# Key-projection split into three bf16 parts: the residual step is divided between the scalar and pool engines, and the first head's maximum stream starts one stage later

A Trainium2 kernel in raw Bass, reviewed for correctness before it was run.

## The reference

~~~python
import numpy as np
import jax
import jax.numpy as jnp
def _softmax(x, axis=-1):
    return jax.nn.softmax(x, axis=axis)
def _gelu(x):
    return jax.nn.gelu(x, approximate=True)
def _silu(x):
    return jax.nn.silu(x)
def _sigmoid(x):
    return jax.nn.sigmoid(x)
def _layernorm(x, axis=-1, eps=1e-05):
    m = jnp.mean(x, axis=axis, keepdims=True)
    v = jnp.var(x, axis=axis, keepdims=True)
    return (x - m) / jnp.sqrt(v + eps)
def _scatter_add(tgt, idx, src, axis=0):
    return tgt.at[idx].add(src)
def _segment_sum(src, seg, n):
    return jax.ops.segment_sum(src, seg, n)
kernel_name = 'mk_xattn_ffn_d1_seqx_r8_882644'
def setup_inputs(seed: int=0):
    np.random.seed(seed)
    _w = jnp.asarray
    def _rec_inputs():
        import jax
        import jax.numpy as jnp
        _rk = jax.random.key(seed)
        x = -0.0003929 + 0.9999 * jax.random.normal(jax.random.fold_in(_rk, 1), (1, 1024, 128), jnp.float32)
        _lenS = 1024 - jax.random.randint(jax.random.fold_in(_rk, 7), (1,), 0, max(1, 1024 // 4) + 1, jnp.int32)
        _lenS2 = 6404 - jax.random.randint(jax.random.fold_in(_rk, 8), (1,), 0, max(1, 6404 // 4) + 1, jnp.int32)
        _ctx_768P = jax.random.normal(jax.random.fold_in(_rk, 11), (1, 16, 96), jnp.float32)
        _ctx_768c = jax.random.dirichlet(jax.random.fold_in(_rk, 511), 0.3 * jnp.ones((16,), jnp.float32), (1, 6404))
        _ctx_768t = jnp.einsum('bsk,bkd->bsd', _ctx_768c, _ctx_768P)
        _ctx_768t = _ctx_768t * jax.lax.rsqrt(jnp.mean(jnp.square(_ctx_768t)) + 1e-12) * 0.953939
        ctx_768 = -0.000630117 + 0.999904 * (_ctx_768t + 0.3 * jax.random.normal(jax.random.fold_in(_rk, 611), (1, 6404, 96), jnp.float32))
        return (x, ctx_768)
    x, ctx_768 = _rec_inputs()
    def _L0_xattn_setup():
        import jax, jax.numpy as jnp
        import numpy as np
        NUM_HEAD = 16
        LN_EPS = 1e-05
        def _layernorm(x, g, b):
            m = jnp.mean(x, axis=-1, keepdims=True)
            v = jnp.var(x, axis=-1, keepdims=True)
            return (x - m) * jax.lax.rsqrt(v + LN_EPS) * g + b
        B, T, N, D, L = (32, 64, 77, 128, 96)
        ks = jax.random.split(jax.random.key(seed), 6)
        s = 0.02
        return {'x': jax.random.normal(ks[0], (B, T, D), jnp.float32), 'xf': jax.random.normal(ks[1], (B, N, L), jnp.float32), 'q_w': jax.random.normal(ks[2], (D, D), jnp.float32) * s, 'q_b': jnp.zeros((D,), jnp.float32), 'k_w': jax.random.normal(ks[3], (L, D), jnp.float32) * s, 'k_b': jnp.zeros((D,), jnp.float32), 'v_w': jax.random.normal(ks[4], (L, D), jnp.float32) * s, 'v_b': jnp.zeros((D,), jnp.float32), 'ln_g': jnp.ones((D,), jnp.float32), 'ln_b': jnp.zeros((D,), jnp.float32), 'tln_g': jnp.ones((L,), jnp.float32), 'tln_b': jnp.zeros((L,), jnp.float32)}
    _L0_xattn_all = _L0_xattn_setup()
    _L0_xattn_in = {k: v for k, v in _L0_xattn_all.items() if k in ('q_w', 'q_b', 'k_w', 'k_b', 'v_w', 'v_b', 'ln_g', 'ln_b', 'tln_g', 'tln_b')}
    del _L0_xattn_all
    def _L0_ffn_setup():
        import jax, jax.numpy as jnp
        import numpy as np
        B, S, D, F, E, R, K = (1, 64, 128, 512, 8, 16, 2)
        SCALING = 32.0 / 16.0
        EPS = 1e-06
        def _forward(x, norm_w, w1, w3, w2, gate_w, a1, b1, a3, b3, a2, b2):
            Bq, Sq, Dq = x.shape
            nx = x * jax.lax.rsqrt(jnp.mean(x * x, axis=-1, keepdims=True) + EPS) * norm_w
            t = nx.reshape(-1, Dq)
            probs = jax.nn.softmax(t @ gate_w.T, axis=-1)
            topw, topi = jax.lax.top_k(probs, K)
            topw = topw / jnp.sum(topw, axis=-1, keepdims=True)
            weights = jnp.sum(jax.nn.one_hot(topi, E, dtype=t.dtype) * topw[..., None], axis=1)
            base1 = t @ w1.T
            base3 = t @ w3.T
            h1 = base1[None] + SCALING * jnp.einsum('etr,efr->etf', jnp.einsum('td,erd->etr', t, a1), b1)
            h3 = base3[None] + SCALING * jnp.einsum('etr,efr->etf', jnp.einsum('td,erd->etr', t, a3), b3)
            act = jax.nn.silu(h1) * h3
            out_e = jnp.einsum('etf,df->etd', act, w2) + SCALING * jnp.einsum('etr,edr->etd', jnp.einsum('etf,erf->etr', act, a2), b2)
            out = jnp.einsum('te,etd->td', weights, out_e)
            return out.reshape(Bq, Sq, Dq)
        key = jax.random.key(seed)
        ks = jax.random.split(key, 12)
        w = lambda k, shape: jax.random.normal(k, shape, dtype=jnp.float32) * 0.02
        return {'x': jax.random.normal(ks[0], (B, S, D), dtype=jnp.float32), 'norm_w': jnp.ones((D,), jnp.float32), 'w1': w(ks[1], (F, D)), 'w3': w(ks[2], (F, D)), 'w2': w(ks[3], (D, F)), 'gate_w': w(ks[4], (E, D)), 'a1': w(ks[5], (E, R, D)), 'b1': w(ks[6], (E, F, R)), 'a3': w(ks[7], (E, R, D)), 'b3': w(ks[8], (E, F, R)), 'a2': w(ks[9], (E, R, F)), 'b2': w(ks[10], (E, D, R))}
    _L0_ffn_all = _L0_ffn_setup()
    _L0_ffn_in = {k: v for k, v in _L0_ffn_all.items() if k in ('norm_w', 'w1', 'w3', 'w2', 'gate_w', 'a1', 'b1', 'a3', 'b3', 'a2', 'b2')}
    del _L0_ffn_all
    return {'x': x, 'ctx_768': ctx_768, 'L0_xattn_q_w': _L0_xattn_in['q_w'], 'L0_xattn_q_b': _L0_xattn_in['q_b'], 'L0_xattn_k_w': _L0_xattn_in['k_w'], 'L0_xattn_k_b': _L0_xattn_in['k_b'], 'L0_xattn_v_w': _L0_xattn_in['v_w'], 'L0_xattn_v_b': _L0_xattn_in['v_b'], 'L0_xattn_ln_g': _L0_xattn_in['ln_g'], 'L0_xattn_ln_b': _L0_xattn_in['ln_b'], 'L0_xattn_tln_g': _L0_xattn_in['tln_g'], 'L0_xattn_tln_b': _L0_xattn_in['tln_b'], 'L0_ffn_norm_w': _L0_ffn_in['norm_w'], 'L0_ffn_w1': _L0_ffn_in['w1'], 'L0_ffn_w3': _L0_ffn_in['w3'], 'L0_ffn_w2': _L0_ffn_in['w2'], 'L0_ffn_gate_w': _L0_ffn_in['gate_w'], 'L0_ffn_a1': _L0_ffn_in['a1'], 'L0_ffn_b1': _L0_ffn_in['b1'], 'L0_ffn_a3': _L0_ffn_in['a3'], 'L0_ffn_b3': _L0_ffn_in['b3'], 'L0_ffn_a2': _L0_ffn_in['a2'], 'L0_ffn_b2': _L0_ffn_in['b2']}
def reference(x, ctx_768, L0_xattn_q_w, L0_xattn_q_b, L0_xattn_k_w, L0_xattn_k_b, L0_xattn_v_w, L0_xattn_v_b, L0_xattn_ln_g, L0_xattn_ln_b, L0_xattn_tln_g, L0_xattn_tln_b, L0_ffn_norm_w, L0_ffn_w1, L0_ffn_w3, L0_ffn_w2, L0_ffn_gate_w, L0_ffn_a1, L0_ffn_b1, L0_ffn_a3, L0_ffn_b3, L0_ffn_a2, L0_ffn_b2):
    import jax
    import jax.numpy as jnp
    def _L0_xattn_ref(x, xf, q_w, q_b, k_w, k_b, v_w, v_b, ln_g, ln_b, tln_g, tln_b):
        import jax, jax.numpy as jnp
        import numpy as np
        NUM_HEAD = 16
        LN_EPS = 1e-05
        def _layernorm(x, g, b):
            m = jnp.mean(x, axis=-1, keepdims=True)
            v = jnp.var(x, axis=-1, keepdims=True)
            return (x - m) * jax.lax.rsqrt(v + LN_EPS) * g + b
        B, T, D = x.shape
        N = xf.shape[1]
        H = NUM_HEAD
        dh = D // H
        xn = _layernorm(x, ln_g, ln_b)
        xfn = _layernorm(xf, tln_g, tln_b)
        q = (xn @ q_w + q_b).reshape(B, T, H, dh)
        k = (xfn @ k_w + k_b).reshape(B, N, H, dh)
        v = (xfn @ v_w + v_b).reshape(B, N, H, dh)
        att = jnp.einsum('bthd,bnhd->btnh', q, k) / np.float32(np.sqrt(dh))
        w = jax.nn.softmax(att, axis=2)
        y = jnp.einsum('btnh,bnhd->bthd', w, v).reshape(B, T, D)
        return y
    def _L0_ffn_ref(x, norm_w, w1, w3, w2, gate_w, a1, b1, a3, b3, a2, b2):
        import jax, jax.numpy as jnp
        import numpy as np
        B, S, D, F, E, R, K = (1, 64, 128, 512, 8, 16, 2)
        SCALING = 32.0 / 16.0
        EPS = 1e-06
        def _forward(x, norm_w, w1, w3, w2, gate_w, a1, b1, a3, b3, a2, b2):
            Bq, Sq, Dq = x.shape
            nx = x * jax.lax.rsqrt(jnp.mean(x * x, axis=-1, keepdims=True) + EPS) * norm_w
            t = nx.reshape(-1, Dq)
            probs = jax.nn.softmax(t @ gate_w.T, axis=-1)
            topw, topi = jax.lax.top_k(probs, K)
            topw = topw / jnp.sum(topw, axis=-1, keepdims=True)
            weights = jnp.sum(jax.nn.one_hot(topi, E, dtype=t.dtype) * topw[..., None], axis=1)
            base1 = t @ w1.T
            base3 = t @ w3.T
            h1 = base1[None] + SCALING * jnp.einsum('etr,efr->etf', jnp.einsum('td,erd->etr', t, a1), b1)
            h3 = base3[None] + SCALING * jnp.einsum('etr,efr->etf', jnp.einsum('td,erd->etr', t, a3), b3)
            act = jax.nn.silu(h1) * h3
            out_e = jnp.einsum('etf,df->etd', act, w2) + SCALING * jnp.einsum('etr,edr->etd', jnp.einsum('etf,erf->etr', act, a2), b2)
            out = jnp.einsum('te,etd->td', weights, out_e)
            return out.reshape(Bq, Sq, Dq)
        return _forward(x, norm_w, w1, w3, w2, gate_w, a1, b1, a3, b3, a2, b2)
    x = x + _L0_xattn_ref(_layernorm(x, axis=-1), ctx_768, L0_xattn_q_w, L0_xattn_q_b, L0_xattn_k_w, L0_xattn_k_b, L0_xattn_v_w, L0_xattn_v_b, L0_xattn_ln_g, L0_xattn_ln_b, L0_xattn_tln_g, L0_xattn_tln_b)
    x = x + _L0_ffn_ref(_layernorm(x, axis=-1), L0_ffn_norm_w, L0_ffn_w1, L0_ffn_w3, L0_ffn_w2, L0_ffn_gate_w, L0_ffn_a1, L0_ffn_b1, L0_ffn_a3, L0_ffn_b3, L0_ffn_a2, L0_ffn_b2)
    return x
_drawn_inputs = setup_inputs
def setup_inputs(seed=0):
    import zlib
    import numpy as np
    out = dict(_drawn_inputs(seed))
    spreads = {'L0_xattn_q_b': (0.0, 0.8),
     'L0_xattn_k_b': (0.0, 0.8),
     'L0_xattn_v_b': (0.0, 0.1),
     'L0_xattn_ln_g': (1.0, 0.6),
     'L0_xattn_ln_b': (0.0, 0.8),
     'L0_xattn_tln_g': (1.0, 0.6),
     'L0_xattn_tln_b': (0.0, 0.39),
     'L0_ffn_norm_w': (1.0, 0.6)}
    factors = {'L0_xattn_q_w': 8.0,
     'L0_xattn_k_w': 8.0,
     'L0_ffn_w1': 3.978,
     'L0_ffn_w3': 3.64,
     'L0_ffn_w2': 3.641,
     'L0_ffn_gate_w': 8.0,
     'L0_ffn_a1': 8.0,
     'L0_ffn_b1': 8.0,
     'L0_ffn_a3': 8.0,
     'L0_ffn_b3': 8.0,
     'L0_ffn_a2': 8.0,
     'L0_ffn_b2': 8.0}
    for name, (base, spread) in spreads.items():
        noise = np.random.default_rng([zlib.crc32(name.encode()), seed]).standard_normal(out[name].shape)
        drawn = base * np.exp(spread * noise) if base else spread * noise
        out[name] = jnp.asarray(drawn.astype(out[name].dtype))
    for name, factor in factors.items():
        out[name] = (out[name] * factor).astype(out[name].dtype)
    return out
~~~

## The kernel before

This version passed the check below.

Parts that the change does not touch are left out, as marked.

~~~python
import numpy as np
import concourse.bass as bass
from concourse import mybir
from contextlib import ExitStack
def xattn_ffn(nc, x, ctx_in, q_w, q_b, k_w, k_b, v_w, v_b, ln_g, ln_b, tln_g, tln_b,
              norm_w, w1, w3, w2, gate_w, a1, b1, a3, b3, a2, b2, out):
    fp32 = mybir.dt.float32
    bf16 = mybir.dt.bfloat16
    ALU = mybir.AluOpType
    ACT = mybir.ActivationFunctionType
    AX = mybir.AxisListType
    T, D = x.shape[1], x.shape[2]
    NK, L = ctx_in.shape[1], ctx_in.shape[2]
    H = 16
    DH = D // H
    TA = T // 128
    NT = NK // 128
    NM = NT * 128
    NL = NK - NM
    HALF = T // 2
    F = w1.shape[0]
    FC = F // 128
    E, R = a1.shape[0], a1.shape[1]
    LN_EPS, RMS_EPS, LORA = 1e-5, 1e-6, 2.0
    QSCALE = float(1.0 / np.sqrt(np.float32(DH)))
    QROW = 32
    KR = QROW + 9 * DH
    VW = 32
    YW = DH + 1
    CT = 8
    CW = CT * 128
    NC = -(-NT // CT)
    MB = 512
    GT = MB // 128
    NB = -(-NM // MB)
    MAXB = NB * TA
    AHEAD = 2 * TA
    ROWS_AT = NT - 6
    PR = 5
    PAIRS = NT // 2
    LAG = 3
    MLAG = 3
    EARLY = 4
    TE = EARLY * GT
    KNR = 4
    WSTEPS = 6 + E
    TERMS = [(i, j) for i in range(3) for j in range(3)][:128 // R]
    DOWN_LAG = FC + 2
    HR = 3
    def mx_bank(b):
        return b % 2 if b < 4 else (b - 2) % 3
    LEFT_AT = 2
    def chunk(c):
        return c * CW, min(CW, NM - c * CW)
    def group(g):
        return g * MB, min(MB, NM - g * MB)
    q_parts = nc.dram_tensor("q_parts", (H, 9 * DH, T), bf16, kind="Internal").ap()
    y_parts = nc.dram_tensor("y_parts", (2, H, YW, T), fp32, kind="Internal").ap()
    la_parts = nc.dram_tensor("la_parts", (2, 3, E * R, T), bf16, kind="Internal").ap()
    lb_parts = nc.dram_tensor("lb_parts", (2, 3, E * R, F), bf16, kind="Internal").ap()
    k_parts = nc.dram_tensor("k_parts", (H, 3 * DH, NM), bf16, kind="Internal").ap()
    ctx = ExitStack()
    with ctx:
        def sb(name, shape, dt=fp32):
            return ctx.enter_context(nc.sbuf_tensor(name, shape, dt))
        def pb(name, shape, dt=fp32):
            return ctx.enter_context(nc.psum_tensor(name, shape, dt))
        def sem(name):
            return ctx.enter_context(nc.semaphore(name))
# ... lines 70 to 75 left out
        probs = sb("probs", [128, PR, T])
        blockmax = sb("blockmax", [128, TA, NB + 1])
        negmax = sb("negmax", [128, TA])
        mparts = sb("mparts", [128, TA, 2], bf16)
# ... lines 80 to 88 left out
        ctx_sb = space1[:, 0:NT * L].rearrange("p (j l) -> p j l", l=L)
        kn_t = space1[0:L + 1, NT * L:NT * L + KNR * MB]
        kn_t = kn_t.rearrange("p (g n) -> p g n", g=KNR)
        q_t = space1[:, NT * L + KNR * MB:NT * L + KNR * MB + T]
# ... lines 93 to 128 left out
        QB, LNG, LNB, TLG, TLB, NW = range(6)
# ... lines 130 to 150 left out
        uv_t = op0_w[:, 0:HR * T].rearrange("p (i m t) -> p i m t", i=HR, m=2)
        v_flat = v_all[:, :, :].rearrange("p j d -> p (j d)")
        la = [w.bitcast(bf16).rearrange("p (m t) -> p m t", m=2)
              for w in [v_flat[:, e * T:(e + 1) * T] for e in range(E - 2)] +
              [v_head[i][:, :, :].rearrange("p j w -> p (j w)")[:, 0:T] for i in range(2)]]
        gt = op1_w[:, T + 2 * HALF:T + 2 * HALF + 8 * TA * E].rearrange("p (i a e) -> p i a e", i=8, a=TA)
        gs = sb("gs", [128, 8, TA])
        rden = sb("rden", [128, TA, H])
        first = sb("first", [128, E])
        SC = pb("SC", [128, 2, T])
        MX = pb("MX", [128, 3, MB])
        AC = pb("AC", [128, HALF])
        SCB = SC[:, :, :].rearrange("p a (b c) -> p (a b) c", c=MB)
        names = ("const_ready masks_ready pool_step x_in w_in qw_in cols_in ctx_in_s ctxl_in ffn_in "
                 "rows_ready masks0_ready bn_done sd_done xt_ready xn_ready q_ps q_ready q_hi q_mid q_res q_lo "
                 "cvar_done csd_done cstat_ready cn_ready cn_act_ready ct_ps kn_ready k_ps k_hi k_res k_mid k_lo "
                 "v_ps v_ready k_stored q_stored lt_ps lt_ready lk_ps lk_ready lv_ps lv_ready lrep_ready "
                 "ls_ps ls_ready prep_ps prep_ready prep_sum masked_ready "
                 "lz_ready lp_ready lpt_ps lpt_ready y_ps y_sum var1_done sd1_done zt_ready sq_done ms_done sd2_done "
                 "tn_ready tt_ps tt_ready lg_ps lg_sub lg_exp gates_ready h_ps silu_ready act_ready "
                 "bt_split b_stored b_loaded la_ps la_hi la_mid la_res_done la_ready la_stored base_ps base_ready uv_ready "
                 "down_ps down_used out_ready out_stored").split()
        S = {n: sem(n) for n in names}
        k_loaded = [[sem(f"k_loaded{i}_{c}") for c in range(NC)] for i in range(2)]
        y_stored = [sem(f"y_stored{i}") for i in range(2)]
        kg_loaded = [sem(f"kg_loaded{i}") for i in range(2)]
        y_loaded = sem("y_loaded")
        la_loaded = [sem(f"la_loaded{e}") for e in range(E)]
        q_loaded = sem("q_loaded")
        qm_loaded = sem("qm_loaded")
        st_done = sem("st_done")
# ... lines 182 to 194 left out
        PVC = 3
# ... lines 196 to 199 left out
        def _(sp):
# ... lines 201 to 230 left out
            def load_k(par, h, c):
# ... lines 232 to 234 left out
                for i in range(3):
                    r0 = QROW + 3 * DH * i
                    sp.dma_start(k_op[par][r0:r0 + 3 * DH, n0:n0 + w], src).then_inc(k_loaded[par][c], 16)
            def store_k(gi):
                n0, w = group(gi)
                c, o = gi // 2, (gi % 2) * MB
                sp.wait_ge(S["k_lo"], gi + 1)
                sp.wait_ge(S["k_mid"], gi + 1)
                sp.wait_ge(S["k_hi"], gi + 1)
                for j in range(3):
                    sp.dma_start(k_parts[:, j * DH:(j + 1) * DH, n0:n0 + w],
                                 k_split[c % 2][:, j, o:o + w]).then_inc(S["k_stored"], 16)
            store_k(0)
            sp.wait_ge(S["q_stored"], 9 * 16)
            load_q(q_max[0], 0, qm_loaded)
            load_q(q_exp[0], 0, q_loaded)
            for gi in range(NB):
# ... lines 252 to 257 left out
                for i in range(3):
                    r0 = QROW + 3 * DH * i
                    sp.dma_start(k_op[0][r0:r0 + 3 * DH, n0:n0 + w],
                                 k_parts[0, :, n0:n0 + w]).then_inc(kg_loaded[gi % 2], 16)
                if gi == 2:
                    sp.wait_ge(qm_loaded, 16)
# ... lines 264 to 317 left out
        def _(pool):
            g = nc.gpsimd
            n = 0
            def step(ins):
                nonlocal n
                n += 1
                ins.then_inc(S["pool_step"], 1)
                pool.wait_ge(S["pool_step"], n)
            def block_mask(m, w):
                step(g.memset(m[:, :], 1.0))
# ... lines 328 to 336 left out
            step(g.tensor_copy(ident_b[:, :], ident[:, :]))
            pool.sem_inc(S["const_ready"], 1)
            for i in range(2):
                g.memset(q_max[i][0:QROW, :], 0.0)
                g.memset(q_exp[i][0:QROW, :], 0.0)
                step(g.memset(k_op[i][0:QROW, :], 1.0))
                pool.sem_inc(S["rows_ready"], 1)
                if i == 0:
                    block_mask(head_mask, DH)
                    block_mask(left_mask, NL)
                    pool.sem_inc(S["masks0_ready"], 1)
            for e in range(E):
                g.memset(first[:, e:e + 1], float(E - e))
            block_mask(expert_mask, R)
            pool.sem_inc(S["masks_ready"], 1)
            for i in range(2):
                step(g.tensor_tensor(sum_sel[:, i, :], ident[:, 32 * i:32 * i + YW],
                                     ident[:, 64 + 32 * i:64 + 32 * i + YW], ALU.add))
            for i in range(2):
                pool.sem_inc(y_stored[i], 64)
            pool.wait_ge(S["q_mid"], 1)
            g.tensor_tensor(q_split[:, 2, :], split_r[:, :, :].rearrange("p i n -> p (i n)"),
                            q_split[:, 1, :], ALU.subtract).then_inc(S["q_lo"], 1)
            def v_copy(par, h):
                g.tensor_copy(v_head[par][:, :, 0:DH], v_all[:, :, bass.ds(h * DH, DH)]).then_inc(vh_ready, 1)
            def left_max_copy(h):
                g.tensor_copy(blockmax[:, :, NB:NB + 1], left_max[:, :, bass.ds(h, 1)]).then_inc(lm_ready, 1)
            def mparts_copy(h):
                g.tensor_copy(mparts_all[:, bass.ds(h, 1), :, :].rearrange("p h a s -> p (h a s)"),
                              mparts[:, :, :].rearrange("p a s -> p (a s)")).then_inc(ms_ready, 1)
            for st in range(1, WSTEPS + 2 + LAG):
                gi = st - 1
                if gi < NB:
                    n0, w = group(gi)
                    c, o = gi // 2, (gi % 2) * MB
                    pool.wait_ge(S["k_mid"], gi + 1)
                    g.tensor_tensor(k_split[c % 2][:, 2, o:o + w], split_r[:, gi % 2, 0:w],
                                    k_split[c % 2][:, 1, o:o + w], ALU.subtract).then_inc(S["k_lo"], 1)
                if st == 1:
                    pool.wait_ge(S["lt_ready"], 1)
                    g.tensor_copy(knl_rep[:, :, :],
                                  knl_t[:, :].unsqueeze(1).to_broadcast([L + 1, H, NL])).then_inc(S["lrep_ready"], 1)
                if st in (4, 5):
                    step(g.memset(v_head[st - 4][:, :, :], 0.0))
                    step(g.memset(v_head[st - 4][:, :, DH:DH + 1], 1.0))
                if st == 6:
                    pool.wait_ge(S["ls_ready"], 1)
                    left_max_copy(0)
                e = st - (6 + LAG - 1)
                if 0 <= e < E:
                    if e == 0:
                        pool.wait_ge(S["prep_ready"], 6)
                    if e >= 2:
                        pool.wait_ge(S["prep_ps"], 6 + e - 1)
                    g.tensor_scalar(masked[:, e % 2, :], b2_t[:, :], expert_mask[:, e:e + 1], None,
                                    ALU.mult).then_inc(S["masked_ready"], 1)
                e = st - (6 + LAG + 1)
                if 0 <= e < E:
                    pool.wait_ge(S["prep_ready"], 6 + e + 1)
                    g.tensor_tensor(w2e[:, e, :], w2e[:, e, :], w_t[:, 2, :], ALU.add).then_inc(S["prep_sum"], 1)
            pool.wait_ge(S["v_ready"], NB)
            v_copy(0, 0)
            def after_max(h, more):
                pool.wait_ge(m_ready, h + 1)
                mparts_copy(h)
                if more:
                    left_max_copy(h + 1)
            def head(h, par, more):
                pool.wait_ge(pv_done, h * PAIRS + PVC)
                v_copy(1 - par, h + 1)
                after_max(h + 1, more)
            after_max(0, True)
            pool.wait_ge(S["prep_ready"], WSTEPS)
            bt = b_t[:, :, :].rearrange("p m f -> p (m f)")
            step(g.tensor_copy(b_split[:, 0, :], bt))
            step(g.tensor_tensor(b_res, bt, b_split[:, 0, :], ALU.subtract))
            step(g.tensor_copy(b_split[:, 1, :], b_res))
            g.tensor_tensor(b_split[:, 2, :], b_res, b_split[:, 1, :], ALU.subtract).then_inc(S["bt_split"], 1)
            with pool.Fori(0, H // 2 - 1) as i:
                head(i * 2, 0, True)
                head(i * 2 + 1, 1, True)
            head(H - 2, 0, False)
            for n_h in range(2 * E * FC):
                u, c = n_h // FC, n_h % FC
                pool.wait_ge(S["silu_ready"], n_h + 1)
                if c == 0 and u >= 2:
                    pool.wait_ge(S["down_ps"], u - 1)
                g.tensor_tensor(act_t[:, u % 2, c, :], uv_t[:, n_h % HR, 0, :], uv_t[:, n_h % HR, 1, :],
                                ALU.mult).then_inc(S["act_ready"], 1)
        @block.scalar
        def _(act):
# ... lines 428 to 444 left out
            s.activation(xn_t, SC[:, 0, :], ACT.Identity, bias=cols[:, LNB:LNB + 1],
                         scale=cols[:, LNG:LNG + 1]).then_inc(S["xn_ready"], 1)
            act.wait_ge(S["cvar_done"], 1)
            s.activation(statl[:, 2:3], statl[:, 1:2], ACT.Sqrt)
            s.activation(stat[:, 2, 0:TE], stat[:, 1, 0:TE], ACT.Sqrt).then_inc(S["csd_done"], 1)
            def kn_evac(gi):
                n0, w = group(gi)
                act.wait_ge(S["ct_ps"], gi + 1)
                if gi >= KNR:
                    act.wait_ge(S["v_ps"], gi - KNR + 1)
                s.activation(kn_t[0:L, gi % KNR, 0:w], SCB[0:L, 0, 0:w], ACT.Identity,
                             bias=cols[0:L, TLB:TLB + 1], scale=cols[0:L, TLG:TLG + 1]).then_inc(S["kn_ready"], 1)
            kn_evac(0)
            act.wait_ge(S["q_ready"], 1)
            s.activation(q_split[:, 0, :], q_t, ACT.Copy).then_inc(S["q_hi"], 1)
            act.wait_ge(S["lt_ps"], 1)
            s.activation(knl_t[0:L, :], AC[0:L, 0:NL], ACT.Identity, bias=cols[0:L, TLB:TLB + 1],
                         scale=cols[0:L, TLG:TLG + 1]).then_inc(S["lt_ready"], 1)
            act.wait_ge(S["q_res"], 1)
            s.activation(q_split[:, 1, :], split_r[:, :, :].rearrange("p i n -> p (i n)"), ACT.Copy).then_inc(S["q_mid"], 1)
            def ctx_norm(gi):
                for j in range(gi * GT, min(gi * GT + GT, NT)):
                    ins = s.activation(ctx_sb[:, j, :], ctx_sb[:, j, :], ACT.Identity,
                                       bias=stat[:, 1, j:j + 1], scale=stat[:, 3, j:j + 1])
                ins.then_inc(S["cn_act_ready"], 1)
            def k_first(gi):
                n0, w = group(gi)
                c, o = gi // 2, (gi % 2) * MB
                act.wait_ge(S["k_ps"], gi + 1)
                if gi >= 4:
                    act.wait_ge(S["k_stored"], 48 * (gi - 3))
                s.activation(k_split[c % 2][:, 0, o:o + w], SCB[:, 2 + gi % 2, 0:w], ACT.Copy).then_inc(S["k_hi"], 1)
            def k_second(gi):
                n0, w = group(gi)
                c, o = gi // 2, (gi % 2) * MB
                act.wait_ge(S["k_res"], gi + 1)
                s.activation(k_split[c % 2][:, 1, o:o + w], split_r[:, gi % 2, 0:w], ACT.Copy).then_inc(S["k_mid"], 1)
            def v_evac(gi):
                n0, w = group(gi)
                act.wait_ge(S["v_ps"], gi + 1)
                s.activation(v_all[:, gi * GT:gi * GT + w // 128, :].rearrange("p j d -> p (j d)"),
                             AC[:, 0:w], ACT.Copy).then_inc(S["v_ready"], 1)
            def prep_evac(k):
                act.wait_ge(S["prep_ps"], k + 1)
                bank = SCB[:, 1, :]
                if k < 3:
                    ins = s.activation(w_t[:, k, :], bank, ACT.Copy)
                elif k < 5:
                    ins = s.activation(b_t[:, k - 3, :], bank, ACT.Copy, scale=LORA)
                elif k == 5:
                    s.activation(b2_t[:, :], bank[:, 0:D], ACT.Copy)
                    s.activation(a_t[:, :, :].rearrange("p m n -> p (m n)"), bank[:, 128:128 + 2 * E * R], ACT.Copy)
                    ins = s.activation(gate_t[:, :], bank[:, 384:384 + E], ACT.Copy)
                else:
                    ins = s.activation(w2e[:, k - 6, :], bank, ACT.Copy, scale=LORA)
                ins.then_inc(S["prep_ready"], 1)
            for st in range(1, WSTEPS + LAG + 1):
                if st < NB:
                    kn_evac(st)
                if st <= NB:
                    k_first(st - 1)
                if st == 2:
                    act.wait_ge(S["cvar_done"], 2)
                    s.activation(stat[:, 2, TE:NT], stat[:, 1, TE:NT], ACT.Sqrt).then_inc(S["csd_done"], 1)
                if EARLY <= st + 1 < NB:
                    if st + 1 == EARLY:
                        act.wait_ge(S["cstat_ready"], 2)
                    ctx_norm(st + 1)
                if 0 <= st - LAG - 1 < NB:
                    v_evac(st - LAG - 1)
                if st <= NB:
                    k_second(st - 1)
                if 0 <= st - LAG - 1 < WSTEPS:
                    prep_evac(st - LAG - 1)
            def m_rows(par, h):
                act.wait_ge(mt_done, h + 1)
                s.activation(q_exp[par][0:2, :], MX[0:2, 2, :].bitcast(bf16), ACT.Copy).then_inc(mrow_ready, 1)
            act.sem_inc(exp_done, 2)
            act.sem_inc(acc_free, 1)
            m_rows(0, 0)
            def head(h, par, next_max):
                for j in range(NT):
# ... lines 527 to 529 left out
                    if not next_max and j == LEFT_AT + 4:
                        act.wait_ge(S["lpt_ps"], 1)
                        s.activation(left_pt, MX[0:H * NL, 0:2, :].rearrange("p a b -> p (a b)"),
                                     ACT.Copy).then_inc(S["lpt_ready"], 1)
                    if j == ROWS_AT and next_max:
                        m_rows(1 - par, h + 1)
# ... lines 536 to 539 left out
                act.wait_ge(y_stored[par], 32 * (h - par) + 64)
                s.activation(sums[par][:, :], AC[:, :], ACT.Copy).then_inc(acc_free, 1)
            with act.Fori(0, H // 2 - 1) as i:
                head(i * 2, 0, True)
# ... lines 544 to 558 left out
            for m in range(2):
                act.wait_ge(S["la_ps"], m + 1)
                s.activation(la_split[m][:, 0, :], SC[:, 1 - m, :], ACT.Copy).then_inc(S["la_hi"], 1)
            for m in range(2):
                act.wait_ge(S["la_res_done"], m + 1)
                s.activation(la_split[m][:, 1, :], la_res[m], ACT.Copy).then_inc(S["la_mid"], 1)
            act.wait_ge(S["lg_sub"], 1)
            s.activation(gt[:, 1, :, :], gt[:, 0, :, :], ACT.Exp).then_inc(S["lg_exp"], 1)
            for n_b in range(4 * FC):
                hf, c, m = n_b // (2 * FC), n_b // 2 % FC, n_b % 2
                act.wait_ge(S["base_ps"], n_b + 1)
                s.activation(base[hf][:, c, m, :], SCB[:, n_b % 4, :], ACT.Copy).then_inc(S["base_ready"], 1)
            for n_h in range(2 * E * FC):
                act.wait_ge(S["uv_ready"], n_h + 1)
                s.activation(uv_t[:, n_h % HR, 0, :], uv_t[:, n_h % HR, 0, :], ACT.Silu).then_inc(S["silu_ready"], 1)
        @block.vector
        def _(dve):
# ... lines 576 to 604 left out
            def ctx_stats(j0, j1):
                mean, var, t = stat[:, 0, j0:j1], stat[:, 1, j0:j1], stat[:, 3, j0:j1]
                link(v.tensor_tensor(mean, bn[:, j0:j1, 1], bn[:, j0:j1, 4], ALU.add))
                link(v.tensor_tensor(var, bn[:, j0:j1, 1], bn[:, j0:j1, 4], ALU.subtract))
                link(v.tensor_tensor(var, var, var, ALU.mult))
                link(v.tensor_tensor(t, bn[:, j0:j1, 2], bn[:, j0:j1, 5], ALU.add))
                link(v.tensor_scalar(t, t, 1.0 / L, LN_EPS, ALU.mult, ALU.add))
                link(v.tensor_scalar(mean, mean, 0.5, None, ALU.mult))
                v.scalar_tensor_tensor(var, var, 0.25, t, ALU.mult, ALU.add).then_inc(S["cvar_done"], 1)
            def ctx_norm(gi):
                for j in range(gi * GT, gi * GT + GT):
                    ins = v.tensor_scalar(ctx_sb[:, j, :], ctx_sb[:, j, :], stat[:, 0, j:j + 1],
                                          stat[:, 3, j:j + 1], ALU.subtract, ALU.mult)
                ins.then_inc(S["cn_ready"], 1)
            def bn_tiles(j0, j1):
                for j in range(j0, j1):
# ... lines 621 to 628 left out
            ctx_stats(0, TE)
            dve.wait_ge(S["csd_done"], 1)
            link(v.reciprocal(stat[:, 3, 0:TE], stat[:, 2, 0:TE]))
            link(v.reciprocal(statl[:, 3:4], statl[:, 2:3]))
            link(v.tensor_scalar(ctx_left[:, :], ctx_left[:, :], statl[:, 0:1], statl[:, 3:4],
                                 ALU.subtract, ALU.mult))
            dve.sem_inc(S["cstat_ready"], 1)
            ctx_norm(0)
            ctx_norm(1)
            dve.wait_ge(S["q_ps"], 1)
            link(v.tensor_scalar(q_t, SC[:, 1, :], cols[:, QB:QB + 1], QSCALE, ALU.add, ALU.mult))
            dve.sem_inc(S["q_ready"], 1)
            ctx_norm(2)
            dve.wait_ge(S["q_hi"], 1)
            v.tensor_tensor(split_r[:, :, :].rearrange("p i n -> p (i n)"), q_t, q_split[:, 0, :],
                            ALU.subtract).then_inc(S["q_res"], 1)
            ctx_norm(3)
            dve.wait_ge(S["ctx_in_s"], 2 * 16)
            TM = (TE + NT) // 2
            link(bn_tiles(TE, TM))
            def k_residual(gi):
                n0, w = group(gi)
                c, o = gi // 2, (gi % 2) * MB
                dve.wait_ge(S["k_hi"], gi + 1)
                if gi >= 2:
                    dve.wait_ge(S["k_lo"], gi - 1)
                else:
                    dve.wait_ge(S["q_lo"], 1)
                v.tensor_tensor(split_r[:, gi % 2, 0:w], SCB[:, 2 + gi % 2, 0:w],
                                k_split[c % 2][:, 0, o:o + w], ALU.subtract).then_inc(S["k_res"], 1)
            def left_keys(st):
                if st == 1:
                    dve.wait_ge(S["lk_ps"], 1)
                    dve.wait_ge(S["masks0_ready"], 1)
                    link(v.tensor_copy(kl_t[:, :], AC[:, 8:8 + NL]))
                    v.tensor_tensor(kl_bd[:, :, :], kl_t[:, :].unsqueeze(1).to_broadcast([128, H, NL]),
                                    head_mask[:, :].unsqueeze(2).to_broadcast([128, H, NL]),
                                    ALU.mult).then_inc(S["lk_ready"], 1)
                elif st == 2:
                    dve.wait_ge(S["lv_ps"], 1)
                    v.tensor_tensor(v_left[:, 0:D].rearrange("p (h d) -> p h d", h=H),
                                    AC[0:H * NL, 128:256].rearrange("p (h d) -> p h d", h=H),
                                    left_mask[:, :].unsqueeze(2).to_broadcast([H * NL, H, DH]), ALU.mult)
                    v.tensor_copy(v_left[:, D:D + H], left_mask[:, :]).then_inc(S["lv_ready"], 1)
                elif st == 3:
# ... lines 674 to 677 left out
            def max_block(h, b):
                kb, a = b // TA, b % TA
                w = min(MB, NM - kb * MB)
                dve.wait_ge(mb_done, h * MAXB + b + 1)
                v.tensor_reduce(blockmax[:, a, kb:kb + 1], MX[:, mx_bank(b), 0:w], axis=AX.X,
                                op=ALU.max).then_inc(mx_done, 1)
            def max_final(h):
                dve.wait_ge(mx_done, (h + 1) * MAXB)
                dve.wait_ge(lm_ready, h + 1)
                dve.wait_ge(ms_ready, h + 1)
                v.tensor_reduce(negmax[:, :], blockmax[:, :, :], axis=AX.X, op=ALU.max,
                                negate=True).then_inc(max_link, 1)
                dve.wait_ge(max_link, h * 2 + 1)
                v.tensor_copy(mparts[:, :, 0], negmax[:, :]).then_inc(max_link, 1)
                dve.wait_ge(max_link, h * 2 + 2)
                v.tensor_tensor(mparts[:, :, 1], negmax[:, :], mparts[:, :, 0], ALU.subtract).then_inc(m_ready, 1)
            dve.sem_inc(ms_ready, 1)
            for st in range(NB + LAG):
                if 1 <= st <= NB:
                    k_residual(st - 1)
                left_keys(st)
                if st == 1:
                    link(bn_tiles(TM, NT))
                    ctx_stats(TE, NT)
                if st == 2:
                    dve.wait_ge(S["csd_done"], 2)
                    link(v.reciprocal(stat[:, 3, TE:NT], stat[:, 2, TE:NT]))
                    v.scalar_tensor_tensor(stat[:, 1, TE:NT], stat[:, 0, TE:NT], -1.0, stat[:, 3, TE:NT],
                                           ALU.mult, ALU.mult).then_inc(S["cstat_ready"], 1)
                if st >= MLAG and st - MLAG < NB:
                    for b in range((st - MLAG) * TA, (st - MLAG + 1) * TA):
                        max_block(0, b)
            max_final(0)
            for b in range(AHEAD):
                max_block(1, b)
# ... lines 713 to 752 left out
            for a in range(TA):
                v.tensor_scalar(zt[:, a, :], x_sb[:, a, :], mvx[:, a, 0:1], rx[:, 0, a:a + 1],
                                ALU.subtract, ALU.mult).then_inc(S["zt_ready"], 1)
            dve.wait_ge(S["sq_done"], 1)
            v.tensor_scalar(gs[:, 0, :], gs[:, 0, :], 1.0 / D, RMS_EPS, ALU.mult, ALU.add).then_inc(S["ms_done"], 1)
# ... lines 758 to 763 left out
            for m in range(2):
                dve.wait_ge(S["la_hi"], m + 1)
                v.tensor_tensor(la_res[m], SC[:, 1 - m, :], la_split[m][:, 0, :], ALU.subtract).then_inc(S["la_res_done"], 1)
            for m in range(2):
                dve.wait_ge(S["la_mid"], m + 1)
                v.tensor_tensor(la_split[m][:, 2, :], la_res[m], la_split[m][:, 1, :], ALU.subtract).then_inc(S["la_ready"], 1)
            def over_e(col):
                return col.unsqueeze(2).to_broadcast([128, TA, E])
# ... lines 772 to 776 left out
            e_max(gs[:, 1, :], lg)
            v.tensor_tensor(gt[:, 0, :, :], lg, over_e(gs[:, 1, :]), ALU.subtract).then_inc(S["lg_sub"], 1)
            dve.wait_ge(S["lg_exp"], 1)
            link(v.tensor_reduce(gs[:, 2, :], gt[:, 1, :, :], axis=AX.X, op=ALU.add))
# ... lines 781 to 824 left out
        def _(pe):
# ... lines 826 to 837 left out
            def ctx_transpose(gi):
                if gi < EARLY:
                    pe.wait_ge(S["cn_ready"], gi + 1)
                else:
                    pe.wait_ge(S["cn_act_ready"], gi - EARLY + 1)
                if gi >= 1:
                    pe.wait_ge(S["kn_ready"], gi)
                for j in range(gi * GT, min(gi * GT + GT, NT)):
                    o = (j - gi * GT) * 128
                    ins = p.transpose(SCB[0:L, 0, o:o + 128], ctx_sb[:, j, :], ident[:, :])
                ins.then_inc(S["ct_ps"], 1)
            def k_project(gi):
                n0, w = group(gi)
                pe.wait_ge(S["kn_ready"], gi + 1)
                if gi >= 2:
                    pe.wait_ge(S["k_res"], gi - 1)
                p.matmul(SCB[:, 2 + gi % 2, 0:w], kw_sb[:, :], kn_t[:, gi % KNR, 0:w],
                         start=True, stop=True).then_inc(S["k_ps"], 1)
            def v_project(gi):
                n0, w = group(gi)
                if gi == 0:
                    pe.wait_ge(S["ls_ready"], 1)
                else:
                    pe.wait_ge(S["v_ready"], gi)
                for o in range(0, w, 128):
                    ins = p.matmul(AC[:, o:o + 128], kn_t[:, gi % KNR, o:o + 128], vw_sb[:, :],
                                   start=True, stop=True)
                ins.then_inc(S["v_ps"], 1)
            def prep(k):
                bank = SCB[:, 1, :]
                if k == 0:
                    pe.wait_ge(S["ffn_in"], 16 * 16)
                else:
                    pe.wait_ge(S["prep_ready"], k)
                if k < 3:
# ... lines 873 to 877 left out
                elif k == 5:
# ... lines 879 to 881 left out
                    ins = p.transpose(bank[:, 384:384 + E], gate_nat[:, :], ident[0:E, 0:E])
                else:
                    e = k - 6
                    pe.wait_ge(S["masked_ready"], e + 1)
# ... lines 886 to 889 left out
            def max_block(par, h, b):
                kb, a = b // TA, b % TA
                n0, w = group(kb)
                if a == 0 and isinstance(h, int) and h == 0:
                    pe.wait_ge(kg_loaded[kb % 2], 48 * (kb // 2 + 1))
# ... lines 895 to 905 left out
                    pe.wait_ge(mx_done, h * MAXB + b - 2)
                p.matmul(MX[:, mx_bank(b), 0:w], q_max[par][0:KR, a * 128:(a + 1) * 128],
                         k_op[par][0:KR, n0:n0 + w], start=True, stop=True).then_inc(mb_done, 1)
            def max_transpose(h):
                pe.wait_ge(m_ready, h + 1)
                for a in range(TA):
                    ins = p.transpose(MX[0:2, 2, :].bitcast(bf16)[:, a * 128:(a + 1) * 128], mparts[:, a, :],
                                      ident_b[:, :])
                ins.then_inc(mt_done, 1)
            ctx_transpose(0)
            pe.wait_ge(S["csd_done"], 1)
            pe.wait_ge(S["cstat_ready"], 1)
            p.transpose(AC[0:L, 0:NL], ctx_left[:, :], ident[0:NL, 0:NL]).then_inc(S["lt_ps"], 1)
            pe.wait_ge(S["q_ready"], 1)
            pe.wait_ge(S["w_in"], 4 * 16)
            for st in range(NB + LAG):
                stream = []
                if st >= MLAG and st - MLAG < NB:
                    stream = [lambda b=b: max_block(0, 0, b) for b in range((st - MLAG) * TA, (st - MLAG + 1) * TA)]
                if st == MLAG:
                    pe.wait_ge(S["rows_ready"], 1)
                if st + 1 < NB and not stream:
                    ctx_transpose(st + 1)
                for block in stream[0:2]:
                    block()
                if st < NB:
                    k_project(st)
                for block in stream[2:4]:
                    block()
                if st + 1 < NB and stream:
                    ctx_transpose(st + 1)
                if st >= LAG:
                    v_project(st - LAG)
                for block in stream[4:6]:
                    block()
                if st >= LAG:
                    prep(st - LAG)
                for block in stream[6:8]:
                    block()
                if st == 0:
                    pe.wait_ge(S["lt_ready"], 1)
                    p.matmul(AC[:, 8:8 + NL], kw_sb[:, :], knl_t[:, :], start=True, stop=True).then_inc(S["lk_ps"], 1)
                elif st == 1:
                    pe.wait_ge(S["lk_ready"], 1)
                    pe.wait_ge(S["lrep_ready"], 1)
                    p.matmul(AC[0:H * NL, 128:256], knl_rep[:, :, :].rearrange("p h n -> p (h n)"), vw_sb[:, :],
                             start=True, stop=True).then_inc(S["lv_ps"], 1)
                elif st == 2:
                    pe.wait_ge(S["lv_ready"], 1)
                    for a in range(TA):
                        ins = p.matmul(AC[:, a * H * NL:(a + 1) * H * NL], q_t[:, a * 128:(a + 1) * 128],
                                       kl_bd[:, :, :].rearrange("p h n -> p (h n)"), start=True, stop=True)
                    ins.then_inc(S["ls_ps"], 1)
            for k in range(NB, WSTEPS):
                prep(k)
            pe.wait_ge(S["rows_ready"], 2)
            max_transpose(0)
            for b in range(AHEAD):
                max_block(1, 1, b)
            pe.wait_ge(S["prep_ready"], WSTEPS)
            pe.wait_ge(S["k_res"], NB)
            pe.wait_ge(S["v_ready"], NB)
            pe.sem_inc(pv_done, PVC)
            def scores(par, h, j):
                if j == 0:
                    pe.wait_ge(mrow_ready, h + 1)
                    pe.wait_ge(q_loaded, (h + 1) * 16)
                pe.wait_ge(exp_done, h * NT + j + 1)
                for hf in range(2):
                    ins = p.matmul(SC[:, j % 2, hf * HALF:(hf + 1) * HALF], k_op[par][0:KR, j * 128:(j + 1) * 128],
                                   q_exp[par][0:KR, hf * HALF:(hf + 1) * HALF], start=True, stop=True)
                ins.then_inc(st_done, 1)
            def v_products(par, h, k):
                if k == 0:
                    pe.wait_ge(vh_ready, h + 1)
                    pe.wait_ge(acc_free, h + 1)
# ... lines 982 to 1110 left out
_INS = ['x', 'ctx_768', 'L0_xattn_q_w', 'L0_xattn_q_b', 'L0_xattn_k_w', 'L0_xattn_k_b', 'L0_xattn_v_w',
# ... lines 1112 to 1114 left out
def kernel(**inputs):
# ... lines 1116 to 1119 left out
    for name in _INS:
        a = np.ascontiguousarray(inputs[name])
        arrays[f"in_{name}"] = a
        args.append(nc.dram_tensor(f"in_{name}", a.shape, mybir.dt.from_np(a.dtype), kind="ExternalInput").ap())
    out = nc.dram_tensor("out_0", tuple(inputs["x"].shape), mybir.dt.float32, kind="ExternalOutput").ap()
# ... lines 1125 to 1128 left out
~~~

## The change

The change takes the key residual off the vector engine, so that engine can spend the streaming phase on the block maxima. The scalar engine copies each projected key group from PSUM into `split_r` right after it writes the high bf16 part. The pool engine then subtracts the high part in place and raises `k_res`. PE can reuse a key bank as soon as `k_copied` rises, and `MLAG` grows from 3 to 4 to cover the longer chain.

~~~diff
--- before.py
+++ after.py
@@ -38,9 +38,9 @@
     ROWS_AT = NT - 6
     PR = 5
     PAIRS = NT // 2
     LAG = 3
-    MLAG = 3
+    MLAG = 4
     EARLY = 4
     TE = EARLY * GT
     KNR = 4
     WSTEPS = 6 + E
@@ -162,9 +162,9 @@
         AC = pb("AC", [128, HALF])
         SCB = SC[:, :, :].rearrange("p a (b c) -> p (a b) c", c=MB)
         names = ("const_ready masks_ready pool_step x_in w_in qw_in cols_in ctx_in_s ctxl_in ffn_in "
                  "rows_ready masks0_ready bn_done sd_done xt_ready xn_ready q_ps q_ready q_hi q_mid q_res q_lo "
-                 "cvar_done csd_done cstat_ready cn_ready cn_act_ready ct_ps kn_ready k_ps k_hi k_res k_mid k_lo "
+                 "k_copied cvar_done csd_done cstat_ready cn_ready cn_act_ready ct_ps kn_ready k_ps k_hi k_res k_mid k_lo "
                  "v_ps v_ready k_stored q_stored lt_ps lt_ready lk_ps lk_ready lv_ps lv_ready lrep_ready "
                  "ls_ps ls_ready prep_ps prep_ready prep_sum masked_ready "
                  "lz_ready lp_ready lpt_ps lpt_ready y_ps y_sum var1_done sd1_done zt_ready sq_done ms_done sd2_done "
                  "tn_ready tt_ps tt_ready lg_ps lg_sub lg_exp gates_ready h_ps silu_ready act_ready "
@@ -368,8 +368,13 @@
                 gi = st - 1
                 if gi < NB:
                     n0, w = group(gi)
                     c, o = gi // 2, (gi % 2) * MB
+                    pool.wait_ge(S["k_hi"], gi + 1)
+                    pool.wait_ge(S["k_copied"], gi + 1)
+                    g.tensor_tensor(split_r[:, gi % 2, 0:w], split_r[:, gi % 2, 0:w],
+                                    k_split[c % 2][:, 0, o:o + w], ALU.subtract).then_inc(S["k_res"], 1)
+                if gi < NB:
                     pool.wait_ge(S["k_mid"], gi + 1)
                     g.tensor_tensor(k_split[c % 2][:, 2, o:o + w], split_r[:, gi % 2, 0:w],
                                     k_split[c % 2][:, 1, o:o + w], ALU.subtract).then_inc(S["k_lo"], 1)
                 if st == 1:
@@ -473,8 +478,12 @@
                 act.wait_ge(S["k_ps"], gi + 1)
                 if gi >= 4:
                     act.wait_ge(S["k_stored"], 48 * (gi - 3))
                 s.activation(k_split[c % 2][:, 0, o:o + w], SCB[:, 2 + gi % 2, 0:w], ACT.Copy).then_inc(S["k_hi"], 1)
+                act.wait_ge(S["q_lo"], 1)
+                if gi >= 2:
+                    act.wait_ge(S["k_lo"], gi - 1)
+                s.activation(split_r[:, gi % 2, 0:w], SCB[:, 2 + gi % 2, 0:w], ACT.Copy).then_inc(S["k_copied"], 1)
             def k_second(gi):
                 n0, w = group(gi)
                 c, o = gi // 2, (gi % 2) * MB
                 act.wait_ge(S["k_res"], gi + 1)
@@ -645,18 +654,8 @@
             ctx_norm(3)
             dve.wait_ge(S["ctx_in_s"], 2 * 16)
             TM = (TE + NT) // 2
             link(bn_tiles(TE, TM))
-            def k_residual(gi):
-                n0, w = group(gi)
-                c, o = gi // 2, (gi % 2) * MB
-                dve.wait_ge(S["k_hi"], gi + 1)
-                if gi >= 2:
-                    dve.wait_ge(S["k_lo"], gi - 1)
-                else:
-                    dve.wait_ge(S["q_lo"], 1)
-                v.tensor_tensor(split_r[:, gi % 2, 0:w], SCB[:, 2 + gi % 2, 0:w],
-                                k_split[c % 2][:, 0, o:o + w], ALU.subtract).then_inc(S["k_res"], 1)
             def left_keys(st):
                 if st == 1:
                     dve.wait_ge(S["lk_ps"], 1)
                     dve.wait_ge(S["masks0_ready"], 1)
@@ -691,11 +690,9 @@
                 v.tensor_copy(mparts[:, :, 0], negmax[:, :]).then_inc(max_link, 1)
                 dve.wait_ge(max_link, h * 2 + 2)
                 v.tensor_tensor(mparts[:, :, 1], negmax[:, :], mparts[:, :, 0], ALU.subtract).then_inc(m_ready, 1)
             dve.sem_inc(ms_ready, 1)
-            for st in range(NB + LAG):
-                if 1 <= st <= NB:
-                    k_residual(st - 1)
+            for st in range(NB + MLAG):
                 left_keys(st)
                 if st == 1:
                     link(bn_tiles(TM, NT))
                     ctx_stats(TE, NT)
@@ -849,9 +846,9 @@
             def k_project(gi):
                 n0, w = group(gi)
                 pe.wait_ge(S["kn_ready"], gi + 1)
                 if gi >= 2:
-                    pe.wait_ge(S["k_res"], gi - 1)
+                    pe.wait_ge(S["k_copied"], gi - 1)
                 p.matmul(SCB[:, 2 + gi % 2, 0:w], kw_sb[:, :], kn_t[:, gi % KNR, 0:w],
                          start=True, stop=True).then_inc(S["k_ps"], 1)
             def v_project(gi):
                 n0, w = group(gi)
@@ -917,9 +914,9 @@
             pe.wait_ge(S["cstat_ready"], 1)
             p.transpose(AC[0:L, 0:NL], ctx_left[:, :], ident[0:NL, 0:NL]).then_inc(S["lt_ps"], 1)
             pe.wait_ge(S["q_ready"], 1)
             pe.wait_ge(S["w_in"], 4 * 16)
-            for st in range(NB + LAG):
+            for st in range(NB + MLAG):
                 stream = []
                 if st >= MLAG and st - MLAG < NB:
                     stream = [lambda b=b: max_block(0, 0, b) for b in range((st - MLAG) * TA, (st - MLAG + 1) * TA)]
                 if st == MLAG:
@@ -933,13 +930,13 @@
                 for block in stream[2:4]:
                     block()
                 if st + 1 < NB and stream:
                     ctx_transpose(st + 1)
-                if st >= LAG:
+                if LAG <= st < NB + LAG:
                     v_project(st - LAG)
                 for block in stream[4:6]:
                     block()
-                if st >= LAG:
+                if LAG <= st < NB + LAG:
                     prep(st - LAG)
                 for block in stream[6:8]:
                     block()
                 if st == 0:
@@ -962,9 +959,9 @@
             max_transpose(0)
             for b in range(AHEAD):
                 max_block(1, 1, b)
             pe.wait_ge(S["prep_ready"], WSTEPS)
-            pe.wait_ge(S["k_res"], NB)
+            pe.wait_ge(S["k_copied"], NB)
             pe.wait_ge(S["v_ready"], NB)
             pe.sem_inc(pv_done, PVC)
             def scores(par, h, j):
                 if j == 0:
~~~

## The check

The check is the build for the chip, then a run in the instruction-level simulator with its race detector on. The run must end, and the outputs must be finite and agree with the reference within bounds. The ways it can end:

A. it passes
B. a data race: two accesses to the same memory (SBUF, PSUM or DRAM) that nothing orders, a PSUM bank conflict among them
C. a semaphore race: a wait that different increments can meet, or an increment or clear that is not ordered with a wait and can change what the wait sees
D. deadlock or hang: instructions wait on each other for ever, whether the build finds the cycle, the simulator stops, or the run times out
E. NaN or inf turns up in an output or on the way
F. wrong values: finite, but they differ from the reference by more than the check allows
G. a read of memory that was never written or still holds another tile's data, or an access out of bounds
H. the build refuses the kernel: no space, an operand or instruction that the hardware rules do not allow, or a check of the builder such as low-precision accumulation
I. the chip stops the program with an error

## The review, before the run

Sizes: NT = 50, NM = 6400, NB = 13, TA = 8, E = 8, WSTEPS = 14, LAG = 3, MLAG = 4.

**Wait cycle between scalar and pool (least trusted).** `k_res` used to come from the vector engine. It now comes from the pool loop, at `st = gi + 1`. The scalar engine waits for it in `k_second(gi)`, also at its own `st = gi + 1`, and `prep_evac(st - LAG - 1)` follows that wait. The pool loop in turn waits on `prep_ready`, which only `prep_evac` is seen to raise. Both engines issue in order.

- Pool, st = 8: it handles group 7. Then `e = st - (6 + LAG - 1)` is 0, so it runs `pool.wait_ge(S["prep_ready"], 6)`.
- `prep_ready` reaches 6 at `prep_evac(5)`, which the scalar engine issues at st = 9. After st = 8 the count is 5.
- Scalar, st = 9: `kn_evac(9)`, `k_first(8)`, `ctx_norm(10)` and `v_evac(5)` come first. Then `k_second(8)` runs `act.wait_ge(S["k_res"], gi + 1)`, a wait for 9.
- `k_res` = 9 is raised by the pool subtract for gi = 8, at pool st = 9. That lies behind the pool's wait at st = 8.

Pool needs scalar to pass `k_second(8)`, and scalar needs pool to leave st = 8. No other engine raises either count in the code shown.

In the old version `k_residual(8)` on the vector engine needed only `k_hi` 9 and `k_lo` 7. Pool had supplied `k_lo` 7 at st = 7, so scalar could run ahead of the parked pool and reach `prep_evac(5)`. The change removes that slack, and raising `MLAG` does not restore it because it shifts only the maximum blocks. PE, vector and SP then starve behind the pair.

**Stages before that.** Traced from st = 1, they make progress.
- `k_first(0)` waits for `q_lo`, which pool raises before its loop.
- `k_first(2)` waits for `k_lo` 1, from pool st = 1.
- Scalar st = 8 needs `k_res` 8, which pool raises at st = 8 before it parks.
- The wait for `cstat_ready` 2 at scalar st = 3 is met by vector st = 2.
- PE's first maximum block, now at st = 4, has four key projections issued ahead of it.

**`split_r` ordering.** The scalar write for group gi waits for `k_lo` gi − 1, so pool's last read of that half is done. The first two writes wait for `q_lo`. The pool in-place subtract waits for `k_hi` and `k_copied`. Scalar's read waits for `k_res`, and pool's second read waits for `k_mid`. No access is unordered, and the GpSimd-to-GpSimd dependency passes through a semaphore.

**PSUM banks 2 and 3.** Scalar is now the only reader of the projected key groups. PE waits for `k_copied` gi − 1 before it rewrites the bank. The `k_hi` copy precedes that copy on the same in-order engine, and the kernel already relies on this with one increment after several activations. Pool never touches PSUM, since it reads only `split_r` and `k_split`.

**`k_split` reuse.** `k_first` still waits for `k_stored` from gi = 4, and pool's low-part write follows it through `k_mid`. This is safe.

**Loop bounds.** `range(NB + MLAG)` gives 17 stages. The guards `LAG <= st < NB + LAG` keep `v_project` at 13 groups and `prep` at 0 to 12, and the trailing loop adds 13. Vector and PE both run 104 maximum blocks for head 0. `k_copied` totals 13, which matches the final PE wait.

**Numerics and dtypes.** The residual is the same fp32 value minus the same bf16 part, on a different engine. Mixed fp32 and bf16 operands on pool already occur in the low-part step. No uninitialised read was found.

Chances: A 3%, B 2%, C 1%, D 91%, E 0.5%, F 1%, G 0.5%, H 0.5%, I 0.5%.

Forecast: D.

## The result

The version deadlocked.

~~~text
DeadlockException: Deadlock detected!
simulate(): machine quiescent with 22 timeline(s) still parked — deadlock:
  core 0 I-1140: parked on SemWait { wait: SyncWait { sync_type: semaphore, id: 132, ant_name: Some("k_res"), wait_mode: sem_ge_imm, wait_value: Some(9), wait_reg: None }, receive_overhead_ns: 8 }
  core 0 I-1142: parked on DeviceAcquire { device: Engine { engine: Activation, component: WAIT_STAGE }, role: OTHER, parts: DeviceParts { mask: 65535, mode: 0 } }
  core 0 I-1143: parked on DeviceAcquire { device: Engine { engine: Activation, component: WAIT_STAGE }, role: OTHER, parts: DeviceParts { mask: 65535, mode: 0 } }
  core 0 I-1144: parked on DeviceAcquire { device: Engine { engine: Activation, component: WAIT_STAGE }, role: OTHER, parts: DeviceParts { mask: 65535, mode: 0 } }
  core 0 I-1146: parked on DeviceAcquire { device: Engine { engine: Activation, component: WAIT_STAGE }, role: OTHER, parts: DeviceParts { mask: 65535, mode: 0 } }
  core 0 I-181: parked on SemWait { wait: SyncWait { sync_type: semaphore, id: 134, ant_name: Some("k_lo"), wait_mode: sem_ge_imm, wait_value: Some(9), wait_reg: None }, receive_overhead_ns: 0 }
  core 0 I-2674: parked on SemWait { wait: SyncWait { sync_type: semaphore, id: 223, ant_name: Some("mb_done"), wait_mode: sem_ge_imm, wait_value: Some(47), wait_reg: None }, receive_overhead_ns: 7 }
  core 0 I-2676: parked on DeviceAcquire { device: Engine { engine: DVE, component: WAIT_STAGE }, role: OTHER, parts: DeviceParts { mask: 65535, mode: 0 } }
  core 0 I-2678: parked on DeviceAcquire { device: Engine { engine: DVE, component: WAIT_STAGE }, role: OTHER, parts: DeviceParts { mask: 65535, mode: 0 } }
  core 0 I-2680: parked on DeviceAcquire { device: Engine { engine: DVE, component: WAIT_STAGE }, role: OTHER, parts: DeviceParts { mask: 65535, mode: 0 } }
  core 0 I-2682: parked on DeviceAcquire { device: Engine { engine: DVE, component: WAIT_STAGE }, role: OTHER, parts: DeviceParts { mask: 65535, mode: 0 } }
  core 0 I-2684: parked on DeviceAcquire { device: Engine { engine: DVE, component: WAIT_STAGE }, role: OTHER, parts: DeviceParts { mask: 65535, mode: 0 } }
  core 0 I-2686: parked on DeviceAcquire { device: Engine { engine: DVE, component: WAIT_STAGE }, role: OTHER, parts: DeviceParts { mask: 65535, mode: 0 } }
  core 0 I-2688: parked on DeviceAcquire { device: Engine { engine: DVE, component: WAIT_STAGE }, role: OTHER, parts: DeviceParts { mask: 65535, mode: 0 } }
  core 0 I-2690: parked on DeviceAcquire { device: Engine { engine: DVE, component: WAIT_STAGE }, role: OTHER, parts: DeviceParts { mask: 65535, mode: 0 } }
[cut]
~~~

## The repair

A later version passed the same check. Against the failing version:

~~~diff
--- before.py
+++ after.py
@@ -381,19 +381,19 @@
                     pool.wait_ge(S["lt_ready"], 1)
                     g.tensor_copy(knl_rep[:, :, :],
                                   knl_t[:, :].unsqueeze(1).to_broadcast([L + 1, H, NL])).then_inc(S["lrep_ready"], 1)
                 if st in (4, 5):
                     step(g.memset(v_head[st - 4][:, :, :], 0.0))
                     step(g.memset(v_head[st - 4][:, :, DH:DH + 1], 1.0))
                 if st == 6:
                     pool.wait_ge(S["ls_ready"], 1)
                     left_max_copy(0)
-                e = st - (6 + LAG - 1)
+                e = st - (6 + LAG)
                 if 0 <= e < E:
                     if e == 0:
                         pool.wait_ge(S["prep_ready"], 6)
                     if e >= 2:
                         pool.wait_ge(S["prep_ps"], 6 + e - 1)
                     g.tensor_scalar(masked[:, e % 2, :], b2_t[:, :], expert_mask[:, e:e + 1], None,
                                     ALU.mult).then_inc(S["masked_ready"], 1)
                 e = st - (6 + LAG + 1)
                 if 0 <= e < E:
~~~

## Why

The fault is a wait cycle between the scalar engine and the pool engine. The change makes pool raise `k_res` at the top of its stage loop, but leaves an older pool wait, `pool.wait_ge(S["prep_ready"], 6)`, one stage too early for that new duty.

**Code order on pool.** Stage `st` handles group `gi = st - 1`. At st = 8 pool does the residual and low part of group 7, so `k_res` and `k_lo` reach 8. Then `e = st - (6 + LAG - 1)` is 8 - 8 = 0, and pool waits for `prep_ready` 6. The subtract for group 8, which raises `k_res` to 9, comes after this wait, at st = 9.

**Code order on scalar.** At st = 9 come `kn_evac(9)`, `k_first(8)`, `ctx_norm(10)`, `v_evac(5)`, `k_second(8)` and then `prep_evac(5)`. `k_second(8)` waits for `k_res` 9. `prep_evac(5)`, which raises `prep_ready` to 6, comes after it.

So pool, the holder of `k_res` 9, waits for `prep_ready` 6. Scalar, the holder of `prep_ready` 6, waits for `k_res` 9. Neither can pass.

**The tool's message.**
- The first parked entry shows `k_res` with `wait_value: Some(9)`, which is `k_second(8)`. Four entries on the Activation `WAIT_STAGE` are queued on that engine.
- `k_lo` at 9 fits SP in `store_k(8)`. Pool stopped with `k_lo` at 8.
- `mb_done` at 47 is the vector engine's `max_block(0, 46)`. With `MLAG` = 4, blocks 40 to 47 belong to PE st = 9. Blocks 40 to 45 precede `prep(6)` and blocks 46 and 47 follow it. `prep(6)` runs `pe.wait_ge(S["prep_ready"], k)` with k = 6, so PE stops with `mb_done` at 46. This agrees with `prep_ready` standing at 5.

In the old version `k_residual` ran on the vector engine. For group 8 it needed `k_hi` 9 and `k_lo` 7, and pool had already supplied `k_lo` 7. Scalar could reach `prep_evac(5)` while pool was parked, so the early wait did no harm.

**The repair.** The one changed line is `e = st - (6 + LAG)`. Pool now meets the `prep_ready` 6 wait at st = 9, after the subtract for group 8. `k_res` 9 arrives, scalar passes `k_second(8)`, pool gets `k_mid` 9, and `prep_evac(5)` releases pool. This removes the cycle itself and does not merely silence the check.

The same order holds for the neighbouring wait, `6 + e + 1` at `e = st - (6 + LAG + 1)`. It asks for 7 at st = 10, after pool has raised `k_res` 10. That line was already placed correctly and is unchanged. The pool loop runs to st = 18, so all eight values of `e` still occur, at st = 9 to 16.

`MLAG`, `k_copied`, the loop bounds and the PSUM bank handover stay as the change left them, and the repaired version passed with them. They are not the cause.

**Not settled.** The list of parked instructions is cut, and neither pool's nor PE's own wait is in the part printed. Their places come from the code and from the value 47.

## On a chip

Yes, it would hang on a chip too: the two waits close a cycle in program order, so no timing frees them, and the run would end in an execution timeout. This rests on the code and on the Trainium skill, "Debugging Trainium Hangs", which names an unsatisfiable set of semaphore waits as a cause of hangs at kernel level.

## The review in hindsight

The review was right about the place, the mechanism and the letter. The deciding step was to treat the moved `k_res` increment as a new duty of an in-order engine and to look at what else that engine waits for before it. It put numbers on both sides: pool at st = 8 asks for `prep_ready` 6, and scalar at st = 9 asks for `k_res` 9 before it can raise that count.

It also explained why the old version lived, namely that the vector engine needed only `k_hi` 9 and `k_lo` 7 for group 8. The tool's first parked entry carries exactly the count it predicted, `k_res` 9.

It further said that raising `MLAG` does not restore the slack. The run bears this out: it deadlocked with `MLAG` at 4. The repair leaves `MLAG` there and moves the pool block that holds the `prep_ready` 6 wait one stage later.

## What to carry to other kernels

When an increment moves from one engine to another, list every wait that stands before it in the new engine's program order, and check that none of them depends, directly or through another engine, on something that the engine waiting for the moved increment does only after that wait. A wait that was harmless on an engine that was allowed to lag can close a cycle once others need that engine in the same stage. Do the check with real counts, starting at the first trip where each conditional wait fires, here st = 8 on pool against st = 9 on scalar. Shifting the block that holds the wait by a stage, so that the wait follows the increment, was enough here.
